# A change to a kernel

A Trainium2 kernel in raw Bass. Each change is traced through the code before it is run; then its result is given, and at the end why.

## The inputs

The reference program's inputs, by name, type and shape:

~~~text
L0_attn_x: float32 [8, 512, 128]
L0_attn_Wq: float32 [128, 128]
L0_attn_bq: float32 [128]
L0_attn_Wk: float32 [128, 128]
L0_attn_bk: float32 [128]
L0_attn_Wv: float32 [128, 128]
L0_attn_bv: float32 [128]
L0_attn_Wo: float32 [128, 128]
L0_attn_bo: float32 [128]
L0_ffn_gate_w: float32 [8, 128]
L0_ffn_gate_b: float32 [8]
L0_ffn_w1: float32 [8, 128, 176]
L0_ffn_b1: float32 [8, 176]
L0_ffn_w3: float32 [8, 128, 176]
L0_ffn_b3: float32 [8, 176]
L0_ffn_w2: float32 [8, 176, 128]
L0_ffn_b2: float32 [8, 128]
L0_ffn_sw1: float32 [128, 176]
L0_ffn_sb1: float32 [176]
L0_ffn_sw3: float32 [128, 176]
L0_ffn_sb3: float32 [176]
L0_ffn_sw2: float32 [176, 128]
L0_ffn_sb2: float32 [128]
L0_c: float32 [8, 128]
L0_wmod: float32 [128, 768]
~~~

## The kernel

This version passes the check below. Parts that the changes do not touch are left out, as marked.

~~~python
from contextlib import ExitStack
import concourse.bass as bass
from concourse import mybir
F32 = mybir.dt.float32
BF16 = mybir.dt.bfloat16
U32 = mybir.dt.uint32
ALU = mybir.AluOpType
ACT = mybir.ActivationFunctionType
AX_X = mybir.AxisListType.X
P = 128
B, N, D = 8, 512, 128
NH, DH, TOP = 16, 8, 32
NQ = N // P
E, HID = 8, 176
FT = -(-(E + 1) * HID // P)
SCALE = DH ** -0.5
EPS = 1e-5
MASKED = -1e30
TAKEN = -1e38
TILES = ((3, 0), (2, 512), (0, 896), (1, 1024))
# ... lines 21 to 29 stand in the diff
        return
    eng.wait_ge(sem, value)
def apart(eng, sem, value):
# ... lines 33 to 39 stand in the diff
            return ctx.enter_context(nc.sbuf_tensor(name, shape, dt))
        def ps(name, shape):
            return ctx.enter_context(nc.psum_tensor(name, shape, F32))
        def sem(name):
            return ctx.enter_context(nc.semaphore(name))
        W = {}
# ... lines 46 to 51 left out
        c_half = sb("c_half", [P, B])
        c_silu = sb("c_silu", [P, B])
# ... lines 54 to 60 stand in the diff
        xin = sb("xin", [P, NQ, D])
        xres = sb("xres", [P, NQ, D])
# ... lines 63 to 66 left out
        mrs = sb("mrs", [P, 2, NQ])
        nmr = sb("nmr", [P, 2, NQ])
# ... lines 69 to 76 stand in the diff
        TOPV = sb("TOPV", [P, 2, NQ, TOP])
        NMAX = sb("NMAX", [P, 2, NQ])
        E1 = sb("E1", [P, 2, COLS])
        E2 = sb("E2", [P, 2, COLS])
        PT = sb("PT", [P, COLS])
# ... lines 82 to 88 left out
        rdif = sb("rdif", [P, NQ, E])
# ... lines 90 to 93 left out
        rbias = sb("rbias", [P, NQ, E])
        rtop = sb("rtop", [P, NQ, 8])
        ridx = sb("ridx", [P, NQ, 8], U32)
# ... lines 97 to 103 stand in the diff
        ft = sb("ft", [P, 2, N])
        ft1 = sb("ft1", [P, 2, N])
        fr = sb("fr", [P, 2, N])
# ... lines 107 to 109 left out
        osum = sb("osum", [P, NQ, D])
        pS = ps("pS", [P, NC_ * 512])
        pT = ps("pT", [P, 512])
        F0 = ps("F0", [P, 512])
        F1 = ps("F1", [P, 512])
        pY = ps("pY", [P, 512])
        pO = ps("pO", [P, 512])
        WO = NH * (DH + 1)
        o_at = {3: pO[:, 0:WO], 2: pO[:, WO:2 * WO], 1: pO[:, 2 * WO:3 * WO], 0: pS[:, COLS:COLS + WO]}
# ... lines 119 to 125 stand in the diff
            up1_full up3_full gate_full a_done c_done u_done t_done t1_done r_done v_done h_done w2_done
            y_full z_done zT_full fin_done norm_step sub_step pool_step1_in pool_step1 pool_step2"""
        s = {n: sem("s_" + n) for n in names.split()}
        ffn_names = ("w1", "w3", "w2", "sel", "b1", "b3", "b2", "gwT", "gb", "iota")
        block = ctx.enter_context(nc.Block())
        def xrows(d, b):
            return d[bass.ds(b, 1), :, :].rearrange("o (q p) d -> p (o q) d", p=P)
        @block.sync
        def _(sp):
            def load_x(b):
                after(sp, s["ln1_done"], b)
                sp.dma_start(xin[:, :, :], xrows(x_d, b)).then_inc(s["xin_loaded"], 16)
            def load_xres(b):
                after(sp, s["res_done"], b)
                sp.dma_start(xres[:, :, :], xrows(x_d, b)).then_inc(s["xres_loaded"], 16)
# ... lines 141 to 160 stand in the diff
        n_attn_loads = 16 * (len(weights) - len(ffn_names))
        n_ffn_loads = 16 * len(ffn_names)
        @block.gpsimd
        def _(pool):
            pool.memset(minus_half[:, :], -0.5).then_inc(s["const_ready"], 1)
            pool.memset(VX[:, :, :, :], 1.0).then_inc(s["vx_ones"], 1)
# ... lines 167 to 172 stand in the diff
            def rsqrt(ln, bb, bn, step, done):
                apart(pool, s[bn], bb + 1)
                pool.tensor_scalar(veps[:, ln, :], meanvar[:, ln, :, 1], EPS, 1.0, ALU.add, ALU.mult).then_inc(s[step], 1)
                pool.wait_ge(s[step], 3 * bb + 1)
                pool.tensor_tensor(rstd[:, ln, :], veps[:, ln, :], minus_half[:, :], ALU.pow).then_inc(s[step], 1)
                pool.wait_ge(s[step], 3 * bb + 2)
                pool.tensor_tensor(mrs[:, ln, :], meanvar[:, ln, :, 0], rstd[:, ln, :], ALU.mult).then_inc(s[step], 1)
                apart(pool, s[step], 3 * bb + 3)
                pool.tensor_scalar(nmr[:, ln, :], mrs[:, ln, :], -1.0, 1.0, ALU.mult, ALU.mult).then_inc(s[done], 1)
            def neg_max(H, par):
# ... lines 183 to 188 stand in the diff
                    pool.wait_ge(s["e2_done"], 4 * H + k + 1)
                    pool.tensor_tensor(E1[:, par, at:at + n], E1[:, par, at:at + n], E2[:, par, at:at + n],
                                       ALU.subtract).then_inc(s["p_done"], 1)
            def gate_product(T, tp):
                pool.wait_ge(s["c_done"], T + 1)
                pool.tensor_tensor(fu[:, tp, :], fa[:, tp, :], fc[:, tp, :], ALU.mult).then_inc(s["u_done"], 1)
                apart(pool, s["t_done"], T + 1)
                pool.tensor_scalar(ft1[:, tp, :], ft[:, tp, :], 1.0, 1.0, ALU.add, ALU.mult).then_inc(s["t1_done"], 1)
            def weigh(T, tp):
                pool.wait_ge(s["r_done"], T + 1)
                pool.tensor_tensor(fv[:, tp, :], fu[:, tp, :], fr[:, tp, :], ALU.mult).then_inc(s["v_done"], 1)
                pool.wait_ge(s["v_done"], T + 1)
                pool.tensor_tensor(fh[:, tp, :], fv[:, tp, :], ft1[:, tp, :], ALU.mult).then_inc(s["h_done"], 1)
            def head(b, h, ffn, par):
                H = NH * b + h
                neg_max(H, par)
                if ffn:
                    T = FT * (b - 1) + h - FIRST_FFN_HEAD
                    tp = (par + FIRST_FFN_HEAD) % 2
                    gate_product(T, tp)
                    weigh(T, tp)
                keep_selected(H, par)
            def batch(b, prep, ffn):
                head(b, 0, False, 0)
                head(b, 1, False, 1)
                if ffn:
                    rsqrt(1, b - 1, "bn2", "pool_step2", "rstd2")
                if prep:
# ... lines 217 to 237 stand in the diff
                    T = FT * (B - 1) + 1 + 2 * i + j
                    gate_product(T, 1 - j)
                    weigh(T, 1 - j)
        @block.vector
        def _(dve):
            def head(b, h, par):
                H = NH * b + h
                for r in range(TOP // 8):
                    for k, (q, at) in enumerate(TILES):
                        n = P * (q + 1)
                        src = (WORK if r else S)[:, par, at:at + n]
                        if r == 0:
                            if k == 0:
                                apart(dve, s["nmax_done"], H - 1)
                            apart(dve, s["scopied"], NC_ * H + CHUNK_OF[k] + 1)
                        else:
                            apart(dve, s["search"], SEARCH * H + 8 * r - 4 + k + 1)
                        dve.max(TOPV[:, par, q, 8 * r:8 * r + 8], src).then_inc(s["search"], 1)
                    for k, (q, at) in enumerate(TILES):
                        n = P * (q + 1)
                        src = (WORK if r else S)[:, par, at:at + n]
                        if r == 0:
                            apart(dve, s["e2_done"], 4 * (H - 2) + k + 1)
                        apart(dve, s["search"], SEARCH * H + 8 * r + k + 1)
                        dve.match_replace(out=WORK[:, par, at:at + n], in_to_replace=TOPV[:, par, q, 8 * r:8 * r + 8],
                                          in_values=src, imm_value=TAKEN).then_inc(s["search"], 1)
            def statistics(ln, src, bb, step, done):
                for q in range(NQ):
                    dve.bn_stats(stats[:, ln, q, :], src[:, q, :]).then_inc(s[step], 1)
# ... lines 267 to 306 left out
            def routing(b):
                at = [ROUTE * b + 1]
                def step(ins):
                    ins.then_inc(s["route"], 1)
                    at[0] = at[0] + 1
                def settle():
                    apart(dve, s["route"], at[0])
                dve.wait_ge(s["rexp_done"], b + 1)
                dve.wait_ge(s["ffn_loaded"], n_ffn_loads)
# ... lines 316 to 329 left out
                for q in range(NQ):
                    ins = dve.max_index(ridx[:, q, :], rtop[:, q, :], rbias[:, q, :])
# ... lines 332 to 338 left out
                settle()
                step(dve.tensor_tensor(rhit[:, 0, :, :], rhit[:, 0, :, :], rhit[:, 1, :, :], ALU.add))
                settle()
# ... lines 342 to 350 stand in the diff
                    finish(b - 2)
                if ffn:
                    normalise_heads(b - 1, NC_ * (NH * b + 1) + NC_)
                head(b, 1, 1)
                if ffn:
                    residual(b - 1)
                if prep:
                    dve.wait_ge(s["xin_loaded"], 16 * (b + 2))
                    statistics(0, xin, b + 1, "pool_step1_in", "bn1")
                head(b, 2, 0)
                if ffn:
                    logits_minus_max(b - 1)
                head(b, 3, 1)
                if ffn:
                    routing(b - 1)
                with dve.Fori(2, NH // 2) as p:
                    head(b, 2 * p, 0)
                    head(b, 2 * p + 1, 1)
            at = [0]
            def link(ins):
                at[0] += 1
                ins.then_inc(s["setup_dve"], 1)
                dve.wait_ge(s["setup_dve"], at[0])
            dve.wait_ge(s["xin_loaded"], 16)
            statistics(0, xin, 0, "pool_step1_in", "bn1")
            dve.wait_ge(s["setup_act"], 1)
# ... lines 377 to 385 stand in the diff
            for i in (1, 4):
                link(dve.tensor_scalar(mod[:, i, :], mod[:, i, :], 1.0, None, ALU.add))
            for i, m in enumerate((2, 5)):
# ... lines 389 to 407 left out
        def _(act):
            def copy_scores(H, par):
                for i, (lo, hi) in enumerate(CHUNKS):
                    act.wait_ge(s["scores"], NC_ * H + i + 1)
                    if i == 0:
                        after(act, s["search"], SEARCH * (H - 2) + 8)
                        after(act, s["e1_done"], 4 * (H - 1))
                    act.activation(S[:, par, lo:hi], pS[:, lo:hi], ACT.Copy).then_inc(s["scopied"], 1)
            def exp_all(H, par):
                act.wait_ge(s["nmax_done"], H + 1)
                after(act, s["pt_full"], NC_ * (H - 1))
                for k, (q, at) in enumerate(TILES):
                    n = P * (q + 1)
                    act.activation(E1[:, par, at:at + n], S[:, par, at:at + n], ACT.Exp,
                                   bias=NMAX[:, par, q:q + 1], scale=SCALE).then_inc(s["e1_done"], 1)
            def exp_rest(H, par):
                for k, (q, at) in enumerate(TILES):
                    n = P * (q + 1)
# ... lines 426 to 446 stand in the diff
            def layer_norm(ln, src, dst, bb, rstd_sem, done):
                act.wait_ge(s[rstd_sem], bb + 1)
                for q in range(NQ):
                    ins = act.activation(dst[:, q, :], src[:, q, :], ACT.Identity, bias=nmr[:, ln, q:q + 1],
                                         scale=rstd[:, ln, q:q + 1])
                ins.then_inc(s[done], 1)
            def modulate_1(bb):
                act.wait_ge(s["ln1T_full"], bb + 1)
                after(act, s["v_full"], bb)
# ... lines 456 to 469 stand in the diff
                act.activation(VX[:, :, :, 0:DH], F0[:, :].rearrange("p (q h d) -> p q h d", q=NQ, d=DH),
                               ACT.Copy).then_inc(s["v_evac"], 1)
            def attention_out(b):
                act.wait_ge(s["OT_full"], b + 1)
                act.activation(OT[:, :], F0[:, :], ACT.Copy).then_inc(s["OT_evac"], 1)
                act.wait_ge(s["wo_full"], b + 1)
                act.activation(yT[:, :], F1[:, :], ACT.Identity, bias=ga_bo[:, bass.ds(b, 1)],
                               scale=mod[:, 2, bass.ds(b, 1)]).then_inc(s["yT_done"], 1)
            def norm_2(b):
                layer_norm(1, x2, xn2, b, "rstd2", "ln2_done")
                act.wait_ge(s["ln2T_full"], b + 1)
                act.activation(h2T[:, :], F0[:, :], ACT.Identity, bias=mod[:, 3, bass.ds(b, 1)],
                               scale=mod[:, 4, bass.ds(b, 1)]).then_inc(s["h2T_done"], 1)
            def router_exp(b):
                act.wait_ge(s["rsub_done"], b + 1)
# ... lines 485 to 512 stand in the diff
                if ffn:
                    attention_out(b - 1)
                evacuate_probs(H)
# ... lines 516 to 525 left out
                exp_all(H + 3, 1)
                if ffn:
# ... lines 528 to 533 stand in the diff
                exp_rest(H + 3, 1)
                if ffn:
                    route_rows(b - 1)
                    expert_weights(FT * (b - 1), 0)
                with act.Fori(2, NH // 2 - 1) as p:
# ... lines 539 to 555 stand in the diff
            act.wait_ge(s["setup_dve"], SETUP_DVE)
            modulate_1(0)
            evacuate_kq(0)
# ... lines 559 to 569 stand in the diff
            linear_maps(FT * (B - 1), 0, 0)
            route_rows(B - 1)
# ... lines 572 to 578 left out
        def _(pe):
            def four_transposes(dst, src):
                for q in range(NQ):
                    ins = pe.transpose(dst[:, P * q:P * q + P], src[:, q, :] if len(src.shape) == 3
                                       else src[:, P * q:P * q + P], ident[:, :])
# ... lines 584 to 596 stand in the diff
            def values(b, h, next_copied):
                H = NH * b + h
                par = h % 2
                def transposes(i):
                    lo, hi = CHUNKS[i]
                    pe.wait_ge(s["p_done"], 4 * H + (1, 3, 4)[i])
                    after(pe, s["pt_evac"], NC_ * H + i)
                    for c in range(lo, hi, P):
                        ins = pe.transpose(pT[:, c - lo:c - lo + P], E1[:, par, c:c + P], ident[:, :])
                    ins.then_inc(s["pt_full"], 1)
                def product(k):
                    q, at = TILES[k]
                    pe.wait_ge(s["pt_evac"], NC_ * H + CHUNK_OF[k] + 1)
                    pe.wait_ge(s["v_evac"], b + 1)
                    for kb in range(q + 1):
                        ins = pe.matmul(o_at[q][:, h * (DH + 1):(h + 1) * (DH + 1)], PT[:, at + P * kb:at + P * kb + P],
# ... lines 613 to 636 stand in the diff
                pe.wait_ge(s["yT_done"], b + 1)
                four_transposes(F0, yT).then_inc(s["att_full"], 1)
            def norm_2_and_logits(b):
                pe.wait_ge(s["ln2_done"], b + 1)
                four_transposes(F0, xn2).then_inc(s["ln2T_full"], 1)
                pe.wait_ge(s["h2T_done"], b + 1)
                for q in range(NQ):
                    ins = pe.matmul(F1[:, E * q:E * q + E], h2T[:, P * q:P * q + P], W["gwT"][:, :], start=True, stop=True)
                ins.then_inc(s["log_full"], 1)
# ... lines 646 to 706 stand in the diff
                        scores(b, h + 1)
                    elif prep:
                        scores(b + 1, 0)
                    if ffn:
                        if h == 1:
# ... lines 712 to 737 stand in the diff
                .then_inc(s["setup_pe"], 1)
# ... lines 739 to 761 stand in the diff
    import concourse.bacc as bacc
    from concourse.bass_utils import run_bass_kernel_spmd as run
# ... lines 764 to 772 left out
    w2 = np.concatenate([a["L0_ffn_w2"], a["L0_ffn_sw2"][None]], 0).reshape((E + 1) * HID, D)
    w2 = np.pad(w2, ((0, FT * P - w2.shape[0]), (0, 0))).reshape(FT, P, D).transpose(1, 0, 2).reshape(P, FT * D)
# ... lines 775 to 793 stand in the diff
    x_d = nc.dram_tensor("in_x", [B, N, D], F32, kind="ExternalInput").ap()
    w_d = {}
    for name, v in w.items():
# ... lines 797 to 802 stand in the diff
~~~

## The check

Each version is built for the chip and then run in the instruction-level simulator with its race detector on. The run must end, and the outputs must be finite and agree with the reference within bounds. A version can fail by a data race, a semaphore race, a deadlock, NaN or inf, wrong values, a read of memory that it has not written, or a refusal by the build. The simulator fills memory that was never written with NaN and refuses most reads of bytes that still belong to an earlier tile.

## Change 1, to the kernel above

~~~diff
--- before.py
+++ after.py
@@ -21,9 +21,11 @@
 COLS = sum(P * (q + 1) for q, _ in TILES)
 CHUNK_OF = (0, 1, 1, 2)
 CHUNKS = ((0, 512), (512, 1024), (1024, 1280))
+PAIRS = 8
 NC_ = len(CHUNKS)
 SEARCH = 2 * 4 * len(TILES)
-ROUTE = 13
+ROUTE = 12
+WHOLE = 32
 FIRST_FFN_HEAD = NH - FT
 def after(eng, sem, value):
     if isinstance(value, int) and value <= 0:
@@ -33,7 +35,7 @@
     after(eng, sem, value)
     if not isinstance(value, int):
         eng.nop(nofuse=True)
-def build_program(nc, x_d, weights, out_d):
+def build_program(nc, x_d, weights, parts_d, out_d):
     ctx = ExitStack()
     with ctx:
         def sb(name, shape, dt=F32):
@@ -54,7 +56,6 @@
         mod = sb("mod", [P, 6, B])
         g_sign = sb("g_sign", [P, 2, B])
         g_neg = sb("g_neg", [P, 2, B])
-        bq_m = sb("bq_m", [P, 4])
         bo_all = sb("bo_all", [P, 1])
         ga_bo = sb("ga_bo", [P, B])
         minus_half = sb("minus_half", [P, NQ])
@@ -69,8 +70,10 @@
         xn1 = sb("xn1", [P, NQ, D])
         xn2 = sb("xn2", [P, NQ, D])
         hT = sb("hT", [P, N])
-        KT = sb("KT", [P, N])
-        QT = sb("QT", [P, 4, N])
+        KQ = sb("KQ", [P, 2, N])
+        PART = sb("PART", [P, 2, 3, N], BF16)
+        KS = sb("KS", [P, NH // 2, N], BF16)
+        QS = sb("QS", [P, NH // 2, N], BF16)
         VX = sb("VX", [P, NQ, NH, DH + 1])
         S = sb("S", [P, 2, COLS])
         WORK = sb("WORK", [P, 2, COLS])
@@ -97,7 +100,11 @@
         ridf = sb("ridf", [P, NQ, 2])
         rhit = sb("rhit", [P, 2, NQ, E])
         rw = sb("rw", [P, NQ, P])
-        rwT = sb("rwT", [E + 1, N])
+        rhb = sb("rhb", [P, 2, NQ, E], BF16)
+        rrem = sb("rrem", [P, NQ, E])
+        rwT = sb("rwT", [WHOLE + E + 1, N])
+        rwTb = sb("rwTb", [3 * (E + 1), N], BF16)
+        selb = sb("selb", [3 * (E + 1), FT * P], BF16)
         fa = sb("fa", [P, 2, N])
         fc = sb("fc", [P, 2, N])
         fu = sb("fu", [P, 2, N])
@@ -119,7 +126,7 @@
         names = """w_loaded ffn_loaded xin_loaded xres_loaded stored
             const_ready vx_ones rw_ready setup_act setup_dve setup_pe
             scores scopied nmax_done e1_done e2_done search p_done pt_full pt_evac pv_done
-            kq_full k_evac q_evac v_full v_evac
+            k_full q_full k_evac q_evac k_split q_split split_step parts_stored stacked0 stacked1 rsplit sel_ready v_full v_evac
             bn1 rstd1 ln1_done ln1T_full hT_done
             norm_done OT_full OT_evac wo_full yT_done att_full res_done bn2 rstd2 ln2_done ln2T_full h2T_done
             log_full rsub_done rexp_done route rw_done rwT_full rwT_done
@@ -141,20 +148,57 @@
             def store(b):
                 sp.wait_ge(s["fin_done"], b + 1)
                 sp.dma_start(xrows(out_d, b), osum[:, :, :]).then_inc(s["stored"], 16)
+            def store_parts(bb):
+                for par in range(2):
+                    after(sp, s[f"stacked{par}"], 4 * 64 * bb)
+                for side, split in enumerate(("k_split", "q_split")):
+                    sp.wait_ge(s[split], bb + 1)
+                    for a in range(3):
+                        n = min(3, PAIRS - 3 * a)
+                        src = PART[:, side, 0:n, :] if side == 0 else \
+                            PART[:, side, a:a + 1, :].to_broadcast([P, n, N])
+                        sp.dma_start(parts_d[side, 3 * a:3 * a + n, :, :].rearrange("t p n -> p t n"), src)\
+                            .then_inc(s["parts_stored"], 16)
+                sp.wait_ge(s["parts_stored"], 96 * (bb + 1))
+            def load_stacks(bb):
+                with sp.Fori(0, NH // 4) as i:
+                    for par in range(2):
+                        hp = 2 * i + par
+                        done = 4 * 64 * bb + 64 * i
+                        if not (isinstance(bb, int) and bb == 0):
+                            sp.wait_ge(s[f"stacked{par}"], done)
+                            sp.wait_ge(s["scores"], NC_ * (NH * (bb - 1) + 2 * hp + 2))
+                        for side, dst in enumerate((KS, QS)):
+                            for e in range(2):
+                                sp.dma_start(dst[64 * e:64 * e + 64, bass.ds(hp, 1), :].rearrange("r o n -> r (o n)"),
+                                             parts_d[side, :, bass.ds(2 * DH * hp + DH * e, DH), :])\
+                                    .then_inc(s[f"stacked{par}"], 16)
+            def batch(b, old, next_x, prep):
+                if old:
+                    store(b - 2)
+                load_xres(b)
+                if next_x:
+                    load_x(b + 2)
+                if prep:
+                    store_parts(b + 1)
+                    load_stacks(b + 1)
             load_x(0)
             for name in weights:
                 if name not in ffn_names:
                     sp.dma_start(W[name][:, :], weights[name]).then_inc(s["w_loaded"], 16)
-            for name in ffn_names:
+            load_x(1)
+            for name in ffn_names[:1]:
                 sp.dma_start(W[name][:, :], weights[name]).then_inc(s["ffn_loaded"], 16)
-            load_xres(0)
-            load_x(1)
-            with sp.Fori(1, B - 1) as b:
-                load_x(b + 1)
-                load_xres(b)
-                sp.wait_ge(s["fin_done"], b)
-                sp.dma_start(xrows(out_d, b - 1), osum[:, :, :]).then_inc(s["stored"], 16)
-            load_xres(B - 1)
+            store_parts(0)
+            load_stacks(0)
+            for name in ffn_names[1:]:
+                sp.dma_start(W[name][:, :], weights[name]).then_inc(s["ffn_loaded"], 16)
+            batch(0, False, True, True)
+            batch(1, False, True, True)
+            with sp.Fori(2, B - 2) as b:
+                batch(b, True, True, True)
+            batch(B - 2, True, False, True)
+            batch(B - 1, True, False, False)
             store(B - 2)
             store(B - 1)
             sp.wait_ge(s["stored"], 16 * B)
@@ -167,6 +211,7 @@
             pool.memset(rw[:, :, :], 0.0).then_inc(s["rw_ready"], 1)
             pool.wait_ge(s["rw_ready"], 1)
             pool.memset(rw[:, :, E:E + 1], 1.0).then_inc(s["rw_ready"], 1)
+            pool.memset(rw[:, :, WHOLE + E:WHOLE + E + 1], 1.0).then_inc(s["rw_ready"], 1)
             pool.wait_ge(s["w_loaded"], n_attn_loads)
             pool.tensor_copy(identb[:, :], ident[:, :]).then_inc(s["const_ready"], 1)
             pool.tensor_copy(cmaskb[:, :], W["cmask"][:, :]).then_inc(s["const_ready"], 1)
@@ -183,6 +228,31 @@
                 apart(pool, s["search"], SEARCH * H + len(TILES))
                 pool.tensor_scalar(NMAX[:, par, :], TOPV[:, par, :, 0], -SCALE, 1.0, ALU.mult,
                                    ALU.mult).then_inc(s["nmax_done"], 1)
+            def split(bb, side):
+                evac, done = (("k_evac", "k_split"), ("q_evac", "q_split"))[side]
+                at = 4 * bb + 2 * side
+                pool.wait_ge(s[evac], bb + 1)
+                pool.tensor_tensor(KQ[:, side, :], KQ[:, side, :], PART[:, side, 0, :], ALU.subtract)\
+                    .then_inc(s["split_step"], 1)
+                pool.wait_ge(s["split_step"], at + 1)
+                pool.tensor_copy(PART[:, side, 1, :], KQ[:, side, :]).then_inc(s["split_step"], 1)
+                pool.wait_ge(s["split_step"], at + 2)
+                pool.tensor_tensor(PART[:, side, 2, :], KQ[:, side, :], PART[:, side, 1, :], ALU.subtract)\
+                    .then_inc(s[done], 1)
+            def split_weights(b):
+                whole = rw[:, :, WHOLE:WHOLE + E]
+                pool.wait_ge(s["rw_done"], b + 1)
+                steps = (lambda: pool.tensor_copy(rhb[:, 0, :, :], whole),
+                         lambda: pool.tensor_copy(rw[:, :, 0:E], rhb[:, 0, :, :]),
+                         lambda: pool.tensor_tensor(rrem[:, :, :], whole, rhb[:, 0, :, :], ALU.subtract),
+                         lambda: pool.tensor_copy(rhb[:, 1, :, :], rrem[:, :, :]),
+                         lambda: pool.tensor_copy(rw[:, :, E + 1:2 * E + 1], rhb[:, 1, :, :]),
+                         lambda: pool.tensor_tensor(rw[:, :, 2 * E + 2:3 * E + 2], rrem[:, :, :], rhb[:, 1, :, :],
+                                                    ALU.subtract))
+                for i, step in enumerate(steps):
+                    if i:
+                        pool.wait_ge(s["rsplit"], len(steps) * b + i)
+                    step().then_inc(s["rsplit"], 1)
             def keep_selected(H, par):
                 for k, (q, at) in enumerate(TILES):
                     n = P * (q + 1)
@@ -217,21 +287,30 @@
                     rsqrt(0, b + 1, "bn1", "pool_step1", "rstd1")
                 head(b, 2, False, 0)
                 neg_max(NH * b + 3, 1)
+                if prep:
+                    split(b + 1, 0)
+                    split(b + 1, 1)
                 if ffn:
                     gate_product(FT * (b - 1), 0)
                 keep_selected(NH * b + 3, 1)
                 if ffn:
+                    split_weights(b - 1)
                     weigh(FT * (b - 1), 0)
                 with pool.Fori(2, NH // 2) as p:
                     head(b, 2 * p, ffn, 0)
                     head(b, 2 * p + 1, ffn, 1)
             rsqrt(0, 0, "bn1", "pool_step1", "rstd1")
+            split(0, 0)
+            split(0, 1)
+            pool.wait_ge(s["ffn_loaded"], n_ffn_loads)
+            pool.tensor_copy(selb[:, :], W["sel"][:, :]).then_inc(s["sel_ready"], 1)
             batch(0, True, False)
             with pool.Fori(1, B - 1) as b:
                 batch(b, True, True)
             batch(B - 1, False, True)
             rsqrt(1, B - 1, "bn2", "pool_step2", "rstd2")
             gate_product(FT * (B - 1), 0)
+            split_weights(B - 1)
             weigh(FT * (B - 1), 0)
             with pool.Fori(0, (FT - 1) // 2) as i:
                 for j in range(2):
@@ -342,9 +421,9 @@
                 step(dve.tensor_tensor(rdif[:, :, :], rhit[:, 0, :, :], rscore[:, :, :], ALU.mult))
                 settle()
                 after(dve, s["rwT_full"], b)
-                step(dve.tensor_copy(rw[:, :, 0:E], rdif[:, :, :]))
-                settle()
-                dve.tensor_copy(rw[:, :, 0:E], rdif[:, :, :]).then_inc(s["rw_done"], 1)
+                if not isinstance(b, int) or b == 0:
+                    dve.wait_ge(s["rw_ready"], 3)
+                dve.tensor_copy(rw[:, :, WHOLE:WHOLE + E], rdif[:, :, :]).then_inc(s["rw_done"], 1)
             def batch(b, prep, ffn, old):
                 head(b, 0, 0)
                 if old:
@@ -377,9 +456,6 @@
             link(dve.tensor_scalar(c_half[:, :], W["cT"][:, :], 0.5, None, ALU.mult))
             link(dve.scalar_tensor_tensor(out=c_silu[:, :], in0=c_tanh[:, :], scalar=1.0, in1=c_half[:, :],
                                           op0=ALU.add, op1=ALU.mult))
-            for j in range(4):
-                ins = dve.tensor_tensor(bq_m[:, j:j + 1], W["bq"][:, :], W["hmask"][:, j:j + 1], ALU.mult)
-            link(ins)
             dve.wait_ge(s["setup_pe"], 1)
             link(dve.tensor_copy(mod[:, :, :], F0[:, 0:6 * B].rearrange("p (m b) -> p m b", m=6)))
             link(dve.tensor_tensor(bo_all[:, :], W["bo"][:, :], F0[:, 6 * B:6 * B + 1], ALU.add))
@@ -426,21 +502,30 @@
                     act.wait_ge(s["search"], SEARCH * H + SEARCH - 4 + k + 1)
                     act.activation(E2[:, par, at:at + n], WORK[:, par, at:at + n], ACT.Exp,
                                    bias=NMAX[:, par, q:q + 1], scale=SCALE).then_inc(s["e2_done"], 1)
+            def evacuate_chunk(H, i):
+                lo, hi = CHUNKS[i]
+                act.wait_ge(s["pt_full"], NC_ * H + i + 1)
+                if i == 0:
+                    after(act, s["pv_done"], H)
+                act.activation(PT[:, lo:hi], pT[:, 0:hi - lo], ACT.Copy).then_inc(s["pt_evac"], 1)
             def evacuate_probs(H):
-                for i, (lo, hi) in enumerate(CHUNKS):
-                    act.wait_ge(s["pt_full"], NC_ * H + i + 1)
-                    if i == 0:
-                        after(act, s["pv_done"], H)
-                    act.activation(PT[:, lo:hi], pT[:, 0:hi - lo], ACT.Copy).then_inc(s["pt_evac"], 1)
-            def linear_maps(T, t, tp):
+                for i in range(NC_):
+                    evacuate_chunk(H, i)
+            def linear_1(T, t, tp):
                 act.wait_ge(s["up1_full"], T + 1)
                 act.activation(fa[:, tp, :], F0[:, :], ACT.Identity, bias=W["b1"][:, bass.ds(t, 1)])\
                     .then_inc(s["a_done"], 1)
+            def linear_3(T, t, tp):
                 act.wait_ge(s["up3_full"], T + 1)
                 act.activation(fc[:, tp, :], F1[:, :], ACT.Identity, bias=W["b3"][:, bass.ds(t, 1)])\
                     .then_inc(s["c_done"], 1)
+            def half_tanh(T, tp):
                 act.wait_ge(s["u_done"], T + 1)
                 act.activation(ft[:, tp, :], fu[:, tp, :], ACT.Tanh, scale=0.5).then_inc(s["t_done"], 1)
+            def linear_maps(T, t, tp):
+                linear_1(T, t, tp)
+                linear_3(T, t, tp)
+                half_tanh(T, tp)
             def expert_weights(T, tp):
                 act.wait_ge(s["gate_full"], T + 1)
                 act.activation(fr[:, tp, :], F0[:, :], ACT.Copy).then_inc(s["r_done"], 1)
@@ -456,14 +541,13 @@
                 act.activation(hT[:, :], F1[:, :], ACT.Identity, bias=mod[:, 0, bass.ds(bb, 1)],
                                scale=mod[:, 1, bass.ds(bb, 1)]).then_inc(s["hT_done"], 1)
             def evacuate_kq(bb):
-                act.wait_ge(s["kq_full"], 2 * bb + 1)
-                after(act, s["scores"], NC_ * NH * bb)
-                act.activation(KT[:, :], F0[:, :], ACT.Identity, bias=W["bk"][:, 0:1]).then_inc(s["k_evac"], 1)
-                act.wait_ge(s["kq_full"], 2 * bb + 2)
-                for j in range(4):
-                    ins = act.activation(QT[:, j, :], F1[:, :], ACT.Identity, bias=bq_m[:, j:j + 1],
-                                         scale=W["hmask"][:, j:j + 1])
-                ins.then_inc(s["q_evac"], 1)
+                for side, (full, bank, bias, done) in enumerate(
+                        (("k_full", F0, "bk", "k_evac"), ("q_full", F1, "bq", "q_evac"))):
+                    act.wait_ge(s[full], bb + 1)
+                    after(act, s["parts_stored"], 96 * bb)
+                    act.activation(KQ[:, side, :], bank[:, :], ACT.Identity, bias=W[bias][:, 0:1])
+                    act.activation(PART[:, side, 0, :], bank[:, :], ACT.Identity, bias=W[bias][:, 0:1])\
+                        .then_inc(s[done], 1)
             def evacuate_v(bb):
                 act.wait_ge(s["v_full"], bb + 1)
                 after(act, s["pv_done"], NH * bb)
@@ -485,28 +569,40 @@
                 act.activation(rexp[:, :, :], rdif[:, :, :], ACT.Exp).then_inc(s["rexp_done"], 1)
             def route_rows(b):
                 act.wait_ge(s["rwT_full"], b + 1)
-                act.activation(rwT[:, :], F0[0:E + 1, :], ACT.Copy).then_inc(s["rwT_done"], 1)
+                act.activation(rwTb[:, :], F0[0:3 * (E + 1), :], ACT.Copy)
+                act.activation(rwT[WHOLE:WHOLE + E + 1, :], F0[WHOLE:WHOLE + E + 1, :], ACT.Copy)\
+                    .then_inc(s["rwT_done"], 1)
             def gate_experts(b):
                 act.wait_ge(s["y_full"], b + 1)
                 act.activation(zT[:, :], pY[:, :], ACT.Copy, scale=mod[:, 5, bass.ds(b, 1)]).then_inc(s["z_done"], 1)
-            def head(b, h, ffn, par):
+            def head(b, h, ffn, par, more=True):
                 H = NH * b + h
-                copy_scores(H + 1, 1 - par)
-                exp_all(H, par)
+                if more:
+                    copy_scores(H + 1, 1 - par)
                 if ffn:
                     T = FT * (b - 1) + h - FIRST_FFN_HEAD
                     tp = (par + FIRST_FFN_HEAD) % 2
-                    linear_maps(T, h - FIRST_FFN_HEAD, tp)
+                    linear_1(T, h - FIRST_FFN_HEAD, tp)
+                    evacuate_chunk(H - 1, 0)
+                    linear_3(T, h - FIRST_FFN_HEAD, tp)
+                    exp_all(H, par)
+                    evacuate_chunk(H - 1, 1)
+                    half_tanh(T, tp)
+                    evacuate_chunk(H - 1, 2)
                     expert_weights(T, tp)
-                evacuate_probs(H - 1)
+                else:
+                    exp_all(H, par)
+                    evacuate_probs(H - 1)
                 exp_rest(H, par)
-            def batch(b, prep, ffn):
+            def batch(b, prep, ffn, old):
                 H = NH * b
                 copy_scores(H + 1, 1)
                 exp_all(H, 0)
                 if ffn:
                     evacuate_probs(H - 1)
                 evacuate_v(b)
+                if old:
+                    gate_experts(b - 2)
                 exp_rest(H, 0)
                 copy_scores(H + 2, 0)
                 exp_all(H + 1, 1)
@@ -528,6 +624,7 @@
                     router_exp(b - 1)
                 if prep:
                     modulate_1(b + 1)
+                    evacuate_kq(b + 1)
                 if ffn:
                     linear_maps(FT * (b - 1), 0, 0)
                 evacuate_probs(H + 2)
@@ -539,17 +636,7 @@
                     head(b, 2 * p, ffn, 0)
                     head(b, 2 * p + 1, ffn, 1)
                 head(b, NH - 2, ffn, 0)
-                if prep:
-                    evacuate_kq(b + 1)
-                    copy_scores(H + NH, 0)
-                exp_all(H + NH - 1, 1)
-                if ffn:
-                    linear_maps(FT * (b - 1) + FT - 1, FT - 1, 0)
-                    expert_weights(FT * (b - 1) + FT - 1, 0)
-                evacuate_probs(H + NH - 2)
-                exp_rest(H + NH - 1, 1)
-                if ffn:
-                    gate_experts(b - 1)
+                head(b, NH - 1, ffn, 1, more=prep)
             act.wait_ge(s["w_loaded"], n_attn_loads)
             act.activation(c_tanh[:, :], W["cT"][:, :], ACT.Tanh, scale=0.5).then_inc(s["setup_act"], 1)
             layer_norm(0, xin, xn1, 0, "rstd1", "ln1_done")
@@ -559,11 +646,13 @@
             copy_scores(0, 0)
             act.wait_ge(s["vx_ones"], 1)
             act.wait_ge(s["ffn_loaded"], n_ffn_loads)
-            batch(0, True, False)
-            with act.Fori(1, B - 1) as b:
-                batch(b, True, True)
-            batch(B - 1, False, True)
+            batch(0, True, False, False)
+            batch(1, True, True, False)
+            with act.Fori(2, B - 1) as b:
+                batch(b, True, True, True)
+            batch(B - 1, False, True, True)
             evacuate_probs(NH * B - 1)
+            gate_experts(B - 2)
             attention_out(B - 1)
             norm_2(B - 1)
             router_exp(B - 1)
@@ -584,13 +673,14 @@
                 return ins
             def scores(b, h):
                 H = NH * b + h
-                g, j = h // 4, h % 4
-                rows = slice(32 * g, 32 * g + 32)
+                rows = slice(64 * (h % 2), 64 * (h % 2) + 64)
+                if h % 2 == 0:
+                    pe.wait_ge(s[f"stacked{h // 2 % 2}"], 4 * 64 * b + 64 * (h // 4 + 1))
                 for k, (q, at) in enumerate(TILES):
                     n = P * (q + 1)
                     if k != 2:
                         after(pe, s["scopied"], NC_ * (H - 1) + CHUNK_OF[k] + 1)
-                    pe.matmul(pS[:, at:at + n], QT[rows, j, P * q:P * q + P], KT[rows, 0:n], start=True, stop=False)
+                    pe.matmul(pS[:, at:at + n], QS[rows, h // 2, P * q:P * q + P], KS[rows, h // 2, 0:n], start=True, stop=False)
                     ins = pe.matmul(pS[:, at + n - P:at + n], identb[:, :], cmaskb[:, :], start=False, stop=True)
                     if k != 1:
                         ins.then_inc(s["scores"], 1)
@@ -613,24 +703,29 @@
                                         VX[:, kb, h, :], start=kb == 0, stop=kb == q)
                     return ins
                 transposes(0)
+                yield
                 transposes(1)
                 product(0)
+                yield
                 transposes(2)
                 product(1)
+                yield
                 pe.wait_ge(s["scopied"], next_copied)
                 product(2)
                 product(3).then_inc(s["pv_done"], 1)
+                yield
             def project_kq(bb):
                 pe.wait_ge(s["hT_done"], bb + 1)
-                pe.matmul(F0[:, :], W["wkT"][:, :], hT[:, :], start=True, stop=True).then_inc(s["kq_full"], 1)
-                pe.matmul(F1[:, :], W["wqT"][:, :], hT[:, :], start=True, stop=True).then_inc(s["kq_full"], 1)
+                pe.matmul(F0[:, :], W["wkT"][:, :], hT[:, :], start=True, stop=True).then_inc(s["k_full"], 1)
+                pe.matmul(F1[:, :], W["wqT"][:, :], hT[:, :], start=True, stop=True).then_inc(s["q_full"], 1)
             def project_v(bb):
                 for q in range(NQ):
                     ins = pe.matmul(F0[:, P * q:P * q + P], hT[:, P * q:P * q + P], W["wvT"][:, :], start=True, stop=True)
                 ins.then_inc(s["v_full"], 1)
             def attention_out(b):
                 pe.wait_ge(s["norm_done"], b + 1)
-                pe.wait_ge(s["v_evac"], min(b + 2, B) if isinstance(b, int) else b + 2)
+                if not (isinstance(b, int) and b == B - 1):
+                    pe.wait_ge(s["v_evac"], b + 2)
                 four_transposes(F0, osb[:, :, :, :].rearrange("p q h d -> p q (h d)")).then_inc(s["OT_full"], 1)
                 pe.wait_ge(s["OT_evac"], b + 1)
                 pe.matmul(F1[:, :], W["woT"][:, :], OT[:, :], start=True, stop=True).then_inc(s["wo_full"], 1)
@@ -646,61 +741,62 @@
             def norm_1(bb):
                 pe.wait_ge(s["ln1_done"], bb + 1)
                 four_transposes(F1, xn1).then_inc(s["ln1T_full"], 1)
-            def up(T, t):
+            def up1(T, t):
                 pe.matmul(F0[:, :], W["w1"][:, P * t:P * t + P], h2T[:, :], start=True, stop=True)\
                     .then_inc(s["up1_full"], 1)
-                if t and t != FT - 1:
-                    pe.wait_ge(s["c_done"], T)
+            def up3(T, t):
                 pe.matmul(F1[:, :], W["w3"][:, P * t:P * t + P], h2T[:, :], start=True, stop=True)\
                     .then_inc(s["up3_full"], 1)
             def gate(T, t):
-                pe.matmul(F0[:, :], W["sel"][:, P * t:P * t + P], rwT[:, :], start=True, stop=True)\
+                pe.matmul(F0[:, :], selb[:, P * t:P * t + P], rwTb[:, :], start=True, stop=True)\
                     .then_inc(s["gate_full"], 1)
             def down(T, t):
                 pe.wait_ge(s["h_done"], T + 1)
                 pe.matmul(pY[:, :], W["w2"][:, P * t:P * t + P], fh[:, t % 2, :], start=t == 0, stop=False)\
                     .then_inc(s["w2_done"], 1)
-            def expert_tile(b, t, last_copied):
+            def first_tile(b, prep):
+                pe.wait_ge(s["h2T_done"], b + 1)
+                if prep:
+                    pe.wait_ge(s["k_evac"], b + 3)
+                    pe.wait_ge(s["q_evac"], b + 3)
+                else:
+                    pe.wait_ge(s["rsub_done"], b + 1)
+                up1(FT * b, 0)
+                up3(FT * b, 0)
+            def expert_tile(b, t):
                 T = FT * b + t
-                if t == 0:
-                    pe.wait_ge(s["h2T_done"], b + 1)
-                    pe.wait_ge(s["rsub_done"], b + 1)
-                else:
-                    pe.wait_ge(s["r_done"], T)
-                if last_copied is not None:
-                    pe.wait_ge(*last_copied)
-                elif t == FT - 1:
-                    pe.wait_ge(s["c_done"], T)
-                up(T, t)
-                if t:
-                    down(T - 1, t - 1)
-                    weights_of(T, t)
+                pe.wait_ge(s["r_done"], T)
+                up1(T, t)
+                yield
+                pe.wait_ge(s["c_done"], T)
+                up3(T, t)
+                yield
+                down(T - 1, t - 1)
+                yield
+                weights_of(T, t)
+                yield
             def weights_of(T, t):
                 pe.wait_ge(s["a_done"], T + 1)
                 gate(T, t)
             def first_weights(b):
-                pe.wait_ge(s["rw_done"], b + 1)
+                pe.wait_ge(s["rsplit"], 6 * (b + 1))
                 pe.wait_ge(s["a_done"], FT * b + 1)
                 four_transposes(F0, rw).then_inc(s["rwT_full"], 1)
                 pe.wait_ge(s["rwT_done"], b + 1)
                 gate(FT * b, 0)
             def experts_out(b):
                 down(FT * b + FT - 1, FT - 1)
-                pe.matmul(pY[:, :], W["b2"][:, :], rwT[:, :], start=False, stop=True).then_inc(s["y_full"], 1)
+                pe.matmul(pY[:, :], W["b2"][WHOLE:WHOLE + E + 1, :], rwT[WHOLE:WHOLE + E + 1, :], start=False, stop=True).then_inc(s["y_full"], 1)
                 pe.wait_ge(s["z_done"], b + 1)
                 pe.wait_ge(s["c_done"], FT * (b + 1))
                 four_transposes(F1, zT).then_inc(s["zT_full"], 1)
-            def batch(b, prep, ffn):
+            def run(*pieces):
+                for _ in zip(*pieces, strict=True):
+                    pass
+            def batch(b, prep, ffn, old):
                 for h in range(NH):
                     H = NH * b + h
                     last = h == NH - 1
-                    if last and prep:
-                        if ffn:
-                            pe.wait_ge(s["r_done"], FT * (b - 1) + FT - 1)
-                            pe.wait_ge(s["c_done"], FT * (b - 1) + FT - 1)
-                        project_kq(b + 1)
-                        pe.wait_ge(s["k_evac"], b + 2)
-                        pe.wait_ge(s["q_evac"], b + 2)
                     if ffn and h == 1:
                         pe.wait_ge(s["norm_done"], b)
                     if not last:
@@ -712,26 +808,29 @@
                             attention_out(b - 1)
                         elif h == 2:
                             norm_2_and_logits(b - 1)
-                    if h == FIRST_FFN_HEAD and prep:
+                    if h == FIRST_FFN_HEAD:
+                        if prep:
+                            if ffn:
+                                pe.wait_ge(s["rsub_done"], b)
+                            norm_1(b + 1)
+                            project_kq(b + 1)
                         if ffn:
-                            pe.wait_ge(s["rsub_done"], b)
-                        norm_1(b + 1)
-                        pe.wait_ge(s["hT_done"], b + 2)
-                    if ffn and h >= FIRST_FFN_HEAD:
-                        expert_tile(b - 1, h - FIRST_FFN_HEAD, (s["q_evac"], b + 2) if last and prep else None)
+                            first_tile(b - 1, prep)
                     copied = NC_ * (H + 2) if prep or not last else NC_ * (H + 1)
-                    if h:
-                        values(b, h - 1, copied)
+                    if h > FIRST_FFN_HEAD and ffn:
+                        run(expert_tile(b - 1, h - FIRST_FFN_HEAD), values(b, h - 1, copied))
+                    elif h:
+                        run(values(b, h - 1, copied))
                     elif ffn:
-                        values(b - 1, NH - 1, copied)
+                        run(values(b - 1, NH - 1, copied))
                     if h == 0:
                         project_v(b)
+                        if old:
+                            experts_out(b - 2)
                     if ffn and h == FIRST_FFN_HEAD:
                         first_weights(b - 1)
-                if ffn:
-                    experts_out(b - 1)
             pe.wait_ge(s["w_loaded"], n_attn_loads)
-            pe.wait_ge(s["setup_dve"], 3)
+            pe.wait_ge(s["setup_dve"], 2)
             for m in range(6):
                 pe.matmul(F0[:, B * m:B * m + B], W["wmod"][:, D * m:D * m + D], c_silu[:, :], start=True, stop=True)
             pe.matmul(F0[:, 6 * B:6 * B + 1], W["woT"][:, :], W["bv"][:, :], start=True, stop=True)\
@@ -739,23 +838,25 @@
             norm_1(0)
             pe.wait_ge(s["setup_dve"], SETUP_DVE)
             project_kq(0)
-            pe.wait_ge(s["q_evac"], 1)
             pe.wait_ge(s["const_ready"], 3)
             scores(0, 0)
-            batch(0, True, False)
+            batch(0, True, False, False)
             pe.wait_ge(s["ffn_loaded"], n_ffn_loads)
-            with pe.Fori(1, B - 1) as b:
-                batch(b, True, True)
-            batch(B - 1, False, True)
-            values(B - 1, NH - 1, NC_ * NH * B)
+            pe.wait_ge(s["sel_ready"], 1)
+            batch(1, True, True, False)
+            with pe.Fori(2, B - 1) as b:
+                batch(b, True, True, True)
+            batch(B - 1, False, True, True)
+            run(values(B - 1, NH - 1, NC_ * NH * B))
+            experts_out(B - 2)
             attention_out(B - 1)
             norm_2_and_logits(B - 1)
-            for t in range(FT):
-                expert_tile(B - 1, t, None)
-                if t == 0:
-                    first_weights(B - 1)
+            first_tile(B - 1, False)
+            first_weights(B - 1)
+            for t in range(1, FT):
+                run(expert_tile(B - 1, t))
             experts_out(B - 1)
-SETUP_DVE = 18
+SETUP_DVE = 17
 _INS = ["L0_attn_x", "L0_c", "L0_wmod"]
 def kernel(**inputs):
     import numpy as np
@@ -775,19 +876,17 @@
     sel = np.zeros((E + 1, FT * P), np.float32)
     for e in range(E + 1):
         sel[e, e * HID:(e + 1) * HID] = 0.5
-    hmask = np.zeros((P, 4), np.float32)
-    for r in range(P):
-        hmask[r, r // DH % 4] = 1
+    b2 = np.concatenate([a["L0_ffn_b2"], a["L0_ffn_sb2"][None]], 0)
     w = {
         "cT": a["L0_c"].T, "wmod": a["L0_wmod"], "ident": np.eye(P, dtype=np.float32),
-        "cmask": np.triu(np.full((P, P), MASKED, np.float32), 1), "hmask": hmask,
+        "cmask": np.triu(np.full((P, P), MASKED, np.float32), 1),
         "wqT": a["L0_attn_Wq"].T, "wkT": a["L0_attn_Wk"].T, "wvT": a["L0_attn_Wv"].T, "woT": a["L0_attn_Wo"].T,
         "bq": col(a["L0_attn_bq"]), "bk": col(a["L0_attn_bk"]), "bv": col(a["L0_attn_bv"]), "bo": col(a["L0_attn_bo"]),
         "gwT": a["L0_ffn_gate_w"].T, "gb": np.tile(a["L0_ffn_gate_b"][None], (P, 1)),
         "iota": np.tile(np.arange(E, dtype=np.float32)[None], (P, 1)),
         "w1": hidden(a["L0_ffn_w1"], a["L0_ffn_sw1"]), "w3": hidden(a["L0_ffn_w3"], a["L0_ffn_sw3"]), "w2": w2,
         "b1": hidden_col(a["L0_ffn_b1"], a["L0_ffn_sb1"]), "b3": hidden_col(a["L0_ffn_b3"], a["L0_ffn_sb3"]),
-        "b2": np.concatenate([a["L0_ffn_b2"], a["L0_ffn_sb2"][None]], 0), "sel": sel,
+        "b2": np.pad(b2, ((WHOLE, 0), (0, 0))), "sel": np.tile(sel, (3, 1)),
     }
     nc = bacc.Bacc("TRN2", target_bir_lowering=False, num_devices=1)
     arrays = {"in_x": np.ascontiguousarray(a["L0_attn_x"])}
@@ -797,6 +896,7 @@
         arrays["in_" + name] = np.ascontiguousarray(v)
         w_d[name] = nc.dram_tensor("in_" + name, list(v.shape), F32, kind="ExternalInput").ap()
     out_d = nc.dram_tensor("out", [B, N, D], F32, kind="ExternalOutput").ap()
-    build_program(nc, x_d, w_d, out_d)
+    parts_d = nc.dram_tensor("parts", [2, PAIRS, P, N], BF16, kind="Internal").ap()
+    build_program(nc, x_d, w_d, parts_d, out_d)
     r = run(nc, [arrays], core_ids=[0])
     return r.results[0]["out"]
~~~

### Trace

1. Hunks in order.
   - Constants: PAIRS=8, ROUTE 13→12, WHOLE=32; parts_d is a new argument.
   - SBUF: bq_m, KT and QT go. KQ, PART, KS, QS, rhb, rrem, rwTb and selb come. rwT grows to 41 rows.
   - Semaphores: kq_full becomes k_full and q_full; k_split, q_split, split_step, parts_stored, stacked0/1, rsplit and sel_ready are new.
   - SP: store_parts, load_stacks, a new batch order.
   - Pool: a third rw_ready increment, split, split_weights, selb.
   - DVE: routing writes rw[32:40]; the bq_m link is removed.
   - ACT: chunked probability evacuation, KQ/PART evacuation, rwTb and rwT, gate_experts one batch later.
   - PE: scores from QS/KS, generators, first_tile, experts_out later.
   - Host: no hmask; padded b2, tiled sel, DRAM parts.

2. Is the operand layout right? FT = ceil(9·176/128) = 13 and FIRST_FFN_HEAD = 3. The K side stores parts (0,1,2),(0,1,2),(0,1); the Q side stores 0,0,0,1,1,1,2,2. That makes 8 products in 8 slots. A load takes `bass.ds(2 * DH * hp + DH * e, DH)`, rows 16hp+8e, which is head 2hp+e. It lands on rows 64e to 64e+63 of pair hp. PE reads rows 64·(h%2), pair h//2, so the indices agree. Both matmul operands are bf16 and start at 0 or 64. Only the smallest product is dropped.

3. Does split order its accesses? ACT writes KQ and PART part 0, and its FIFO puts k_evac on the second write. Pool waits k_evac bb+1, then split_step 4bb+2side+1 and +2. Each side makes two split_step increments, four per batch, which matches. k_split or q_split follows the third instruction. SP waits both. ACT rewrites only after parts_stored reaches 96·bb, the full six stores of the earlier batch. Closed by `after(act, s["parts_stored"], 96 * bb)`.

4. Is parts_d ordered? store_parts waits both stacked counts at 256·bb before overwriting, and ends with `sp.wait_ge(s["parts_stored"], 96 * (bb + 1))`, the whole total. Reloads therefore see all six stores.

5. load_stacks for bb ≥ 1. Each pair issues 2 sides × 2 heads = 4 DMAs, adding 64 to stacked{hp%2}. Trip i first waits stacked{par} ≥ 256bb+64i, so only one group of four is in flight per semaphore. It also waits scores ≥ 3(16(bb−1)+2hp+2), so both earlier heads have finished reading KS and QS. At bb=1, i=0, par=0 the numbers are 256 and 6; at i=3, par=1 they are 448 and 48. PE waits 256b+64(h//4+1), which only that group can complete.

6. load_stacks(0). The guard is `if not (isinstance(bb, int) and bb == 0):`, so the call with literal 0 skips both waits. Skipping scores is sound, as KS and QS have no earlier reader. Is skipping the stacked wait sound?
   - stacked0 gets trips i=0,1,2,3 for hp=0,2,4,6, sixteen DMAs adding 256 in all, with no wait between them. stacked1 gets hp=1,3,5,7 likewise.
   - PE executes `pe.wait_ge(s[f"stacked{h // 2 % 2}"], 4 * 64 * b + 64 * (h // 4 + 1))`. For b=0, h=0 this is stacked0 ≥ 64, with up to sixteen DMAs able to supply it.
   - Each DMA's 16 does not land at once: the engines it uses post separate increments. The Trainium skill's page on DMA bandwidth and descriptors says completion is not FIFO per issuing engine, and that in-flight DMAs sharing one semaphore can let a wait pass early; it asks for one semaphore per in-flight slot.
   - Thus hp=2 increments can fill the 64 while a part of hp=0 is outstanding. PE then reads `KS[rows, h // 2, 0:n]` at pair 0 without an order. h=4 waits 128 and h=8 waits 192, with the same ambiguity; on stacked0 only h=12, at 256, needs the whole total.

7. Could something else order those groups? SP continues with the remaining ffn loads and batch(0) without waiting on stacked in load_stacks(0). PE has no other wait on these loads: `pe.wait_ge(s["q_evac"], 1)` is removed and would not cover them anyway. The finding stands.

8. Routing. One step is removed and ROUTE falls by one. rw columns are 0–7 high, 8 one, 9–16 middle, 18–25 low, 32–39 whole, 40 one; 17 and 26 keep zero. sel is tiled three times over 27 rows, so the shared expert counts once. DVE waits rw_ready 3. split_weights waits rw_done and chains six rsplit counts; PE waits 6(b+1). Reuse of rw is held by `after(dve, s["rwT_full"], b)`. b2 and rwT both use rows 32–40. This closes.

9. PSUM reuse. project_kq at h=3 follows rsub_done and h2T_done. first_tile(b−1) waits k_evac and q_evac b+2, so F0 and F1 are free. project_v's F0 follows product(2)'s scopied wait, which ACT meets only after the last expert_weights. experts_out(b−2) leaves zT in F1 until finish(b−2); attention_out(b−1) waits norm_done, which DVE raises after finish. These close.

10. Deadlock. In an expert head ACT goes linear_1, chunk 0, linear_3, exp_all, chunk 1, half_tanh, chunk 2, expert_weights, exp_rest. PE goes up1 and transposes(0), up3 and transposes(1), down and transposes(2), gate and the last products. Each ACT wait is fed by a piece already reachable. Both generators yield four times, so strict zip agrees. load_stacks(0) has no blocking wait and the ffn loads follow it, so Pool's ffn_loaded wait is met. SP's store(b−2) needs only batch b, h=0 work. No cycle is seen.

11. Setup. The bq_m link is gone, so PE's wait 3→2 and SETUP_DVE 18→17 both match. The SBUF total cannot be formed because allocations are left out.

12. Weighing. The certain fault is structural: in the first batch, stacked0 ≥ 64 and the like can be met by increments of different DMA groups. The possible early read of KS or QS follows from that same wait, so the semaphore race ranks first and the data race second. The forecast is a semaphore race on stacked0/stacked1 at the first scores.

Verdict before the run: it fails with a semaphore race (chance of passing: 14 in 100).

### Result

The version failed with a semaphore race.

~~~text
SemaphoreRace: SP (I-96) increments semaphore 129:s_stacked0 from 64 to 80 and is not ordered after PE (I-6824)'s wait for it >= 64, which can be met by SP (I-96) (incremented it to 16), SP (I-109) (incremented it to 32), SP (I-116) (incremented it to 48), SP (I-123) (incremented it to 64) and also by SP (I-109) (incremented it to 32), SP (I-116) (incremented it to 48), SP (I-123) (incremented it to 64) and this update: on hardware the wait may pass after either.
~~~

## Trying a fix

Step 6 of the trace found this fault. I-96, I-109, I-116 and I-123 are the four DMAs of one group on `stacked0`; I-96's next trip takes 64 to 80, unordered with PE's wait for 64. `load_stacks(0)` must settle each semaphore's earlier group before it issues the next.

~~~diff
--- before.py
+++ after.py
@@ -161,17 +161,22 @@
                             .then_inc(s["parts_stored"], 16)
                 sp.wait_ge(s["parts_stored"], 96 * (bb + 1))
+            def load_group(bb, i):
+                for par in range(2):
+                    hp = 2 * i + par
+                    after(sp, s[f"stacked{par}"], 4 * 64 * bb + 64 * i)
+                    if not (isinstance(bb, int) and bb == 0):
+                        sp.wait_ge(s["scores"], NC_ * (NH * (bb - 1) + 2 * hp + 2))
+                    for side, dst in enumerate((KS, QS)):
+                        for e in range(2):
+                            sp.dma_start(dst[64 * e:64 * e + 64, bass.ds(hp, 1), :].rearrange("r o n -> r (o n)"),
+                                         parts_d[side, :, bass.ds(2 * DH * hp + DH * e, DH), :])\
+                                .then_inc(s[f"stacked{par}"], 16)
             def load_stacks(bb):
-                with sp.Fori(0, NH // 4) as i:
-                    for par in range(2):
-                        hp = 2 * i + par
-                        done = 4 * 64 * bb + 64 * i
-                        if not (isinstance(bb, int) and bb == 0):
-                            sp.wait_ge(s[f"stacked{par}"], done)
-                            sp.wait_ge(s["scores"], NC_ * (NH * (bb - 1) + 2 * hp + 2))
-                        for side, dst in enumerate((KS, QS)):
-                            for e in range(2):
-                                sp.dma_start(dst[64 * e:64 * e + 64, bass.ds(hp, 1), :].rearrange("r o n -> r (o n)"),
-                                             parts_d[side, :, bass.ds(2 * DH * hp + DH * e, DH), :])\
-                                    .then_inc(s[f"stacked{par}"], 16)
+                if isinstance(bb, int) and bb == 0:
+                    for i in range(NH // 4):
+                        load_group(bb, i)
+                else:
+                    with sp.Fori(0, NH // 4) as i:
+                        load_group(bb, i)
             def batch(b, old, next_x, prep):
                 if old:
~~~

In the first batch SP now waits for 64, 128 and 192 on each stacked semaphore before adding the next four DMAs, so each PE wait counts one settled group and later increments follow it. The unrolled calls let `after` drop the zero wait; every new wait is met by DMAs already issued, so no deadlock comes from it. Later batches keep their waits. The main risk is a second fault that this early message hid, in the routing, the PSUM reuse or the wrong values. Chance of passing: 77 in 100.

The patched version passed the check.

The run confirms that holding each group until the earlier ones are counted clears the check, with no second fault hidden behind it; the patched version was not run on a chip. The patch cures the fault. It gives up, in the first batch, the overlap of later groups with unfinished ones on the same semaphore, and unrolls that loop. The printed code shows no other place to mend: the six stores on `parts_stored` are waited for whole.

## Why change 1 failed

The rule that decides the case is the one step 6 takes from the Trainium skill's DMA page: completion is not FIFO per issuing engine, so groups in flight on one semaphore can fill each other's counts. Before the change no DMA wrote an operand of the scores. PE read `KT` and `QT`, which ACT wrote, and waited through lines such as `pe.wait_ge(s["q_evac"], 1)`.

By that page a chip could be affected: PE could read `KS` or `QS` before they landed (not run).

The trace in hindsight. The forecast was right, and step 6 decided it. Step 9 states as general three orders that do not hold in every batch.

One is "project_v's F0 follows product(2)'s scopied wait". In batch 0, `ffn` is false and h is 0, so no `values` runs before `project_v(0)`. F0 is ordered there through `scores(0, 0)`'s stacked wait, which needs `store_parts(0)` and so `k_evac`.

Likewise `project_kq(1)` in batch 0 follows neither `rsub_done` nor `h2T_done`, whose waits are under `ffn`; its write of F0 follows `hT_done`, which ACT raises after `evacuate_v(0)`. In batch B - 1 `prep` is false, and `first_tile` waits `rsub_done` in place of `k_evac` and `q_evac`. Step 9's order of `norm_done` after `finish` rests on left-out definitions.

The second fault named, the early read of `KS` or `QS`, goes with the same repair. The first run stopped at this race and left the other steps' closings open; the patched version passed, so the check found no fault in what they cover.

To carry over. When a change puts several groups of DMAs on one semaphore and a wait counts only some of them, check for every call, first batch included, that each group the wait does not count is issued after that wait or after the counted total has arrived, or that it has another semaphore. A wait for the whole total of all groups issued so far needs no hold between them.
